# A change to a kernel

A Trainium2 kernel in raw Bass. Each change is traced through the code before it is run; then its result is given, and at the end why.

## The inputs

From the reference program:

~~~python
kernel_name = 'mk_xattn_ffn_d4_seqx_r8_a59b2f'
~~~

The reference program's inputs, by name, type and shape:

~~~text
x: float32 [32, 128, 128]
ctx_1024: float32 [32, 128, 128]
L0_xattn_Wg: float32 [128, 8]
L0_xattn_bg: float32 [8]
L0_xattn_W1: float32 [8, 128, 512]
L0_xattn_b1: float32 [8, 512]
L0_xattn_W2: float32 [8, 512, 128]
L0_xattn_b2: float32 [8, 128]
L0_ffn_centroids: float32 [8, 128]
L0_ffn_routing_bias: float32 [8]
L0_ffn_Wfc_r: float32 [8, 512, 128]
L0_ffn_Wproj_r: float32 [8, 128, 512]
L0_ffn_Wfc_sh: float32 [2, 512, 128]
L0_ffn_Wproj_sh: float32 [2, 128, 512]
L1_xattn_Wq: float32 [128, 128]
L1_xattn_bq: float32 [128]
L1_xattn_Wk: float32 [128, 128]
L1_xattn_bk: float32 [128]
L1_xattn_Wv: float32 [128, 128]
L1_xattn_bv: float32 [128]
L1_xattn_Wo: float32 [128, 128]
L1_xattn_bo: float32 [128]
L1_ffn_gate_w: float32 [8, 128]
L1_ffn_fc1_w: float32 [8, 512, 128]
L1_ffn_fc1_b: float32 [8, 1, 512]
L1_ffn_fc2_w: float32 [8, 512, 128]
L1_ffn_fc2_b: float32 [8, 1, 128]
L2_xattn_w_concat: float32 [128, 128]
L2_ffn_weight: float32 [128, 128]
L2_ffn_bias: float32 [128]
L3_xattn_Wq: float32 [16, 128, 8]
L3_xattn_Wk: float32 [16, 128, 8]
L3_xattn_Wv: float32 [16, 128, 8]
L3_xattn_Wo: float32 [128, 128]
L3_ffn_router_w: float32 [32, 128]
L3_ffn_router_bias: float32 [32]
L3_ffn_gate_w: float32 [32, 128, 128]
L3_ffn_up_w: float32 [32, 128, 128]
L3_ffn_down_w: float32 [32, 128, 128]
L3_ffn_sgate_w: float32 [512, 128]
L3_ffn_sup_w: float32 [512, 128]
L3_ffn_sdown_w: float32 [128, 512]
~~~

## The kernel

This version passes the check below. Parts that the changes do not touch are left out, as marked.

~~~python
from contextlib import ExitStack
import numpy as np
import concourse.bass as bass
from concourse import mybir
F32 = mybir.dt.float32
F32R = mybir.dt.float32r
BF16 = mybir.dt.bfloat16
F16 = mybir.dt.float16
FP8 = mybir.dt.float8e4
U32 = mybir.dt.uint32
ALU = mybir.AluOpType
ACT = mybir.ActivationFunctionType
AX = mybir.AxisListType
D = 128
TILES = 32
N = TILES * D
CH = 512
CHUNKS = N // CH
TPC = CH // D
PAIRS = CHUNKS // 2
EPS = 1e-5
EP = 40
# ... lines 23 to 28 stand in the diff
BIG = 1e30
class Counter:
    def __init__(self, sem, base, per, slots):
        self.sem, self.base, self.per, self.slots = sem, base, per, slots
        self.credit = per * slots
    def done(self, i):
        return i * self.per + (self.base + self.per * (1 + self.slots))
    def free(self, i):
        return i * self.per + (self.base + self.per)
class Chain:
    def __init__(self, sem):
        self.sem, self.count = sem, 0
# ... lines 41 to 44 left out
class Core:
    def __init__(self, nc, ctx):
        self.nc, self.ctx, self.counters, self.chains = nc, ctx, {}, {}
        self.passed = ctx.enter_context(nc.semaphore("s_passed"))
    def sb(self, name, shape, dt=F32, ctx=None):
        return (ctx or self.ctx).enter_context(self.nc.sbuf_tensor(name, shape, dt))
    def ps(self, name, ctx, shape=(128, CH), dt=F32):
        return ctx.enter_context(self.nc.psum_tensor(name, list(shape), dt))
    def counter(self, name, items, per=1, slots=2):
        if name not in self.counters:
            self.counters[name] = [self.ctx.enter_context(self.nc.semaphore(f"s_{name}")), 0]
        sem, base = self.counters[name]
        self.counters[name][1] += (items + slots) * per
        return Counter(sem, base, per, slots)
# ... lines 59 to 62 left out
def cols(i, n=CH):
    return bass.ds(i * n, n)
def mm3(pe, out, ah, al, bh, bl, start=True, stop=True):
    pe.matmul(out, ah, bh, start=start, stop=False)
    pe.matmul(out, ah, bl, start=False, stop=False)
    return pe.matmul(out, al, bh, start=False, stop=stop)
def spread(ap, n):
    return ap.unsqueeze(2).to_broadcast([ap.shape[0], ap.shape[1], n])
class Weights:
    def __init__(self, k, name, kind, w_dram, ctx):
        self.columns = 3 * D if kind == "swiglu" else 8 * D
# ... lines 74 to 87 left out
        there, high, both = self.fetched[0], self.first_high, self.first_split
# ... lines 89 to 95 left out
def make_select(k, pool):
# ... lines 97 to 99 left out
    for part in range(3):
        made(pool, pool.affine_select(out=sel, in_=sel, compare_op=ALU.not_equal, fill=1.0,
                                      base=-EP * part, pattern=[[-1, MAXE], [0, D]], channel_multiplier=1))
def setup_phase(k, x, ctxT, router_w, router_b, logits):
    nc = k.nc
    with ExitStack() as here:
        stage = k.sb("ctx_stage", [128, 2, CH], F32, here)
# ... lines 107 to 109 left out
        loaded = k.counter("loaded", 4, 16)
# ... lines 111 to 118 left out
        def _(sp):
            sp.nop().then_inc(loaded.sem, loaded.credit)
            for a in arrived:
                sp.nop().then_inc(a.sem, a.credit)
            sp.dma_start(wr[:], router_w).then_inc(loaded.sem, 16)
            sp.dma_start(br[:], router_b.partition_broadcast(128)).then_inc(loaded.sem, 16)
            with sp.Fori(0, PAIRS) as it:
                for u in range(2):
                    c = it * 2 + u
                    sp.wait_ge(low.sem, low.free(c))
                    sp.sem_inc(k.passed, 1)
                    sp.wait_ge(scored.sem, scored.free(c))
                    sp.sem_inc(k.passed, 1)
                    sp.dma_start(stage[:, u], ctxT[:, cols(c)]).then_inc(arrived[u].sem, 16)
            sp.dma_start(k.X[:, :N // 2], x[:, :N // 2]).then_inc(loaded.sem, 16)
            sp.dma_start(k.X[:, N // 2:], x[:, N // 2:]).then_inc(loaded.sem, 16)
            sp.wait_ge(loaded.sem, loaded.done(3))
# ... lines 136 to 142 left out
        def _(dve):
            for s in (high, low, kept):
                dve.nop().then_inc(s.sem, s.credit)
            dve.wait_ge(loaded.sem, loaded.done(1))
            with dve.Fori(0, PAIRS) as it:
                for u in range(2):
                    c = it * 2 + u
                    dve.wait_ge(arrived[u].sem, arrived[u].done(it))
                    hi, lo = (k.context[:, cols(c, TPC), part, :] for part in range(2))
                    tok = stage[:, u].rearrange("p (t q) -> p t q", q=D)
                    dve.tensor_copy(hi, tok).then_inc(high.sem, 1)
                    dve.wait_ge(high.sem, high.done(c))
                    dve.tensor_tensor(lo, tok, hi.bitcast(F32), ALU.subtract).then_inc(low.sem, 1)
                    dve.wait_ge(scored.sem, scored.done(c))
                    dve.tensor_tensor(
                        logits[:, cols(c, TPC * 8)].rearrange("p (t e) -> p t e", e=8),
                        ps[u][:, :TPC * 8].rearrange("p (t e) -> p t e", e=8),
                        br[:].unsqueeze(1).to_broadcast([128, TPC, 8]), ALU.add).then_inc(kept.sem, 1)
        @block.tensor
        def _(pe):
            pe.nop().then_inc(scored.sem, scored.credit)
            pe.wait_ge(loaded.sem, loaded.done(1))
            with pe.Fori(0, PAIRS) as it:
                for u in range(2):
# ... lines 167 to 169 left out
                    for t in range(TPC):
# ... lines 171 to 173 left out
def norm_phase(k, name, add_y=False, add_xn=False, router=None, quant=None, new_select=False,
               weights=None):
    nc = k.nc
    with ExitStack() as here:
        ystage = k.sb(f"{name}_ystage", [128, 2, CH], F32, here)
        bst = k.sb(f"{name}_bst", [128, 2, TPC, 6], F32, here)
        agg = k.sb(f"{name}_agg", [128, 2, TPC, 2], F32, here)
# ... lines 181 to 184 left out
        xn = k.sb(f"{name}_xn", [128, 4, TPC, D], F32, here)
        xs = k.sb(f"{name}_xs", [128, 2, CH], F32, here)
# ... lines 187 to 198 left out
        normed = k.counter("normed", CHUNKS, slots=4)
        turned = k.counter("turned", CHUNKS, slots=4)
# ... lines 201 to 206 left out
        xn_added = k.counter("xn_added", CHUNKS, slots=4) if add_xn else None
# ... lines 208 to 210 left out
        if router:
# ... lines 212 to 214 left out
            n_loads = 1 if br_dram is None else 2
        if quant:
# ... lines 217 to 222 left out
            x8 = k.sb(f"{name}_x8", [128, 2, CH], FP8, here)
            x16 = k.sb(f"{name}_x16", [128, 2, CH], F16, here)
            o16 = k.sb(f"{name}_o16", [128, 2, CH], F16, here)
        loaded = k.counter("loaded", n_loads, 16) if n_loads else None
# ... lines 227 to 231 left out
        if n_loads:
            @block.sync
            def _(sp):
                sp.nop().then_inc(loaded.sem, loaded.credit)
                if router:
                    sp.dma_start(wr[:], wr_dram).then_inc(loaded.sem, 16)
                    if br_dram is not None:
                        sp.dma_start(br[:], br_dram.partition_broadcast(128)).then_inc(loaded.sem, 16)
                if quant:
                    sp.dma_start(wf[:], w_dram).then_inc(loaded.sem, 16)
                    sp.dma_start(bq[:], b_dram).then_inc(loaded.sem, 16)
                sp.wait_ge(loaded.sem, loaded.done(n_loads - 1))
        @block.scalar
        def _(act):
# ... lines 246 to 248 left out
            if add_y:
                with act.Fori(0, PAIRS) as it:
                    for u in range(2):
                        c = it * 2 + u
                        act.wait_ge(returned.sem, returned.free(c))
                        act.sem_inc(k.passed, 1)
                        act.activation(ystage[:, u], k.Y[:, cols(c)], ACT.Copy).then_inc(staged.sem, 1)
            act.wait_ge(var_eps.sem, var_eps.done(0))
            act.activation(std[:], var[:], ACT.Sqrt).then_inc(rooted.sem, 1)
            with act.Fori(0, PAIRS) as it:
                for u in range(2):
# ... lines 260 to 265 left out
                    if not quant:
                        act.sem_inc(k.passed, 1)
                        act.activation(k.xn[:, 0, cols(c)], psb[u][:], ACT.Copy).then_inc(high.sem, 1)
# ... lines 269 to 275 left out
        def _(pe):
# ... lines 277 to 287 left out
            if n_loads:
                pe.wait_ge(loaded.sem, loaded.done(n_loads - 1))
# ... lines 290 to 331 left out
        def _(dve):
# ... lines 333 to 335 left out
            if n_loads:
                dve.wait_ge(loaded.sem, loaded.done(n_loads - 1))
# ... lines 338 to 344 left out
            with dve.Fori(0, PAIRS) as it:
                chunks = [(u, it * 2 + u) for u in range(2)]
                if add_y:
                    for u, c in chunks:
                        dve.wait_ge(returned.sem, returned.done(c))
                        dve.tensor_tensor(k.X[:, cols(c)], k.X[:, cols(c)], psa[u][:], ALU.add).then_inc(added.sem, 1)
                for u, c in chunks:
# ... lines 352 to 354 left out
                    dve.sem_inc(k.passed, 1)
# ... lines 356 to 358 left out
                for u, c in chunks:
                    dve.wait_ge(stats.sem, stats.done(c))
                    dve.wait_ge(kept_mv.sem, kept_mv.free(c))
                    dve.sem_inc(k.passed, 1)
# ... lines 363 to 386 left out
            def split(i, w):
                chunks = [(u, i * 4 + (2 * w + u)) for u in range(2)]
                for u, c in chunks:
                    dve.wait_ge(taken.sem, taken.done(c))
                    if quant:
                        dve.sem_inc(k.passed, 1)
# ... lines 393 to 395 left out
                        dve.sem_inc(k.passed, 1)
# ... lines 397 to 401 left out
                if quant:
                    for u, c in chunks:
                        dve.wait_ge(rounded.sem, rounded.done(c))
                        dve.tensor_scalar(k.Y[:, cols(c)], o16[:, u], bq[:], None, ALU.add).then_inc(kept.sem, 1)
                if router:
                    for u, c in chunks:
                        dve.wait_ge(scored.sem, scored.done(c))
                        out = logits[:, cols(c, TPC * E)]
                        if br_dram is None:
                            dve.tensor_copy(out, psl[u][:, :TPC * E]).then_inc(kept.sem, 1)
# ... lines 412 to 424 left out
def finish_phase(k, out):
    nc = k.nc
    with ExitStack() as here:
# ... lines 428 to 435 left out
        def _(act):
            act.nop().then_inc(staged.sem, staged.credit)
            with act.Fori(0, PAIRS) as it:
                for u in range(2):
                    c = it * 2 + u
                    act.wait_ge(returned.sem, returned.free(c))
                    act.sem_inc(k.passed, 1)
                    act.activation(ystage[:, u], k.Y[:, cols(c)], ACT.Copy).then_inc(staged.sem, 1)
# ... lines 444 to 455 left out
        def _(dve):
            dve.nop().then_inc(added.sem, added.credit)
            with dve.Fori(0, PAIRS) as it:
                for u in range(2):
                    c = it * 2 + u
                    dve.wait_ge(returned.sem, returned.done(c))
                    dve.tensor_tensor(k.X[:, cols(c)], k.X[:, cols(c)], psa[u][:], ALU.add).then_inc(added.sem, 1)
        @block.sync
        def _(sp):
            sp.nop().then_inc(stored.sem, stored.credit)
            with sp.Fori(0, PAIRS) as it:
                for u in range(2):
                    c = it * 2 + u
                    sp.wait_ge(added.sem, added.done(c))
                    sp.sem_inc(k.passed, 1)
                    sp.dma_start(out[:, cols(c)], k.X[:, cols(c)]).then_inc(stored.sem, 16)
            sp.wait_ge(stored.sem, stored.done(CHUNKS - 1))
def route_phase(k, name, E, top, logits, rule, shared=0, bias=None, cap=None, weights=None):
    nc = k.nc
    W = TILES * E
    with ExitStack() as here:
# ... lines 477 to 486 left out
        loaded = k.counter("loaded", 1, 16) if bias is not None else None
# ... lines 488 to 495 left out
        ready = k.counter("rev_ready", 1)
# ... lines 497 to 509 left out
        def _(sp):
            if bias is not None:
                sp.nop().then_inc(loaded.sem, loaded.credit)
                sp.dma_start(br[:], bias.partition_broadcast(128)).then_inc(loaded.sem, 16)
                sp.wait_ge(loaded.sem, loaded.done(0))
# ... lines 515 to 517 left out
        def _(pool):
            pool.nop().then_inc(ready.sem, ready.credit)
# ... lines 520 to 529 left out
            pool.nop().then_inc(ready.sem, 1)
# ... lines 531 to 545 left out
        def _(pe):
            for s in (pturned, counted):
                pe.nop().then_inc(s.sem, s.credit)
            if cap is not None:
                pe.wait_ge(ready.sem, ready.done(0))
# ... lines 551 to 554 left out
            flat = parts[:].rearrange("p t s e -> p (t s e)")
# ... lines 556 to 564 left out
        def _(dve):
            for s in (shifted, split, pkept, masks_ready):
                dve.nop().then_inc(s.sem, s.credit)
            if bias is not None:
                dve.wait_ge(loaded.sem, loaded.done(0))
# ... lines 570 to 585 left out
            dve.wait_ge(ready.sem, ready.done(0))
# ... lines 587 to 609 left out
            if cap is not None:
# ... lines 611 to 614 left out
                src, dst, s = total[0], total[1], E
                while s < top * W:
                    link(dve, dve.tensor_copy(dst[:, :s], src[:, :s]))
                    link(dve, dve.tensor_tensor(dst[:, s:], src[:, s:], src[:, :top * W - s], ALU.add))
                    src, dst, s = dst, src, 2 * s
# ... lines 620 to 630 left out
            with dve.Fori(0, PAIRS) as it:
                for u in range(2):
                    c = it * 2 + u
                    dve.wait_ge(pturned.sem, pturned.done(c))
                    dve.tensor_copy(k.combT[:, cols(c)], psc[u][:3 * EP, :]).then_inc(pkept.sem, 1)
# ... lines 636 to 638 left out
def moe_phase(k, name, E, kind, weights, b1_dram=None, b2_dram=None):
# ... lines 640 to 644 left out
    Q = WC // 4
    HB = CH if glu else 2 * CH
# ... lines 647 to 649 left out
    half = E // 2
    steps = E * CHUNKS
    with ExitStack() as here:
# ... lines 653 to 665 left out
        loaded = k.counter("loaded", 2 if b1_dram is not None else 0, 16)
        arrived = [k.counter(f"arrived{v}", half, 16) for v in range(2)]
        whigh = k.counter("w_high", 4 * E, slots=8)
        wsplit = k.counter("w_split", 4 * E, slots=8)
# ... lines 670 to 674 left out
        second = k.counter("second_product", steps, slots=RH)
# ... lines 676 to 681 left out
        def sweep(eng, step):
            with eng.Fori(0, half - 1) as i:
                for j in range(STEPS):
                    step(i, j, False)
            for j in range(STEPS):
                step(half - 1, j, True)
# ... lines 688 to 692 left out
        def _(sp):
            sp.nop().then_inc(loaded.sem, loaded.credit)
            for a in arrived:
                sp.nop().then_inc(a.sem, a.credit)
            if b1_dram is not None:
                sp.dma_start(b1[:], b1_dram).then_inc(loaded.sem, 16)
                sp.dma_start(b2[:], b2_dram).then_inc(loaded.sem, 16)
# ... lines 700 to 702 left out
            with sp.Fori(0, half - 1) as i:
                for v in range(2):
                    sp.wait_ge(wsplit.sem, wsplit.free(i * 8 + (4 * v + 11)))
                    sp.sem_inc(k.passed, 1)
                    sp.dma_start(raw[:, v], w_dram[:, bass.ds(i * (2 * WC) + (v + 2) * WC, WC)]) \
                        .then_inc(arrived[v].sem, 16)
        @block.gpsimd
        def _(pool):
            for s in (whigh, wsplit, summed):
                pool.nop().then_inc(s.sem, s.credit)
            def split(i, v, q):
                n = i * 8 + (4 * v + q)
                part = slice(q * Q, q * Q + Q)
                pool.tensor_scalar(wh[:, v % 2, part], raw[:, v % 2, part], 1.0, None, ALU.mult) \
                    .then_inc(whigh.sem, 1)
                pool.wait_ge(whigh.sem, whigh.done(n))
                pool.tensor_tensor(wl[:, v % 2, part], raw[:, v % 2, part],
                                              wh[:, v % 2, part].bitcast(F32), ALU.subtract).then_inc(wsplit.sem, 1)
# ... lines 721 to 725 left out
            def step(i, j, last):
                c, v = j % CHUNKS, j // CHUNKS
                if 1 <= c <= 4 and not (last and v == 1):
                    if c == 1:
# ... lines 730 to 734 left out
                        pool.sem_inc(k.passed, 1)
# ... lines 736 to 739 left out
                pool.tensor_tensor(k.Y[:, c * CH:c * CH + CH], k.Y[:, c * CH:c * CH + CH], yt[:, j % 2],
# ... lines 741 to 743 left out
        def _(pe):
            for s in (first, second, bcast):
                pe.nop().then_inc(s.sem, s.credit)
            def up(i, j):
                c, v = j % CHUNKS, (j // CHUNKS) % 2
                t = i * STEPS + j
                xh, xl = (k.xn[:, part, c * CH:c * CH + CH] for part in range(2))
                if c == 0:
                    pe.wait_ge(wsplit.sem, wsplit.done(i * 8 + (4 * (j // CHUNKS) + 3)))
                for p in range(PER):
# ... lines 754 to 758 left out
                    for f in range(2):
                        w = slice((2 * p + f) * D, (2 * p + f) * D + D)
                        last = mm3(pe, bank[:, f * CH:f * CH + CH], wh[:, v, w], wl[:, v, w], xh, xl)
                    last.then_inc(first.sem, 1)
            def down(i, j):
# ... lines 764 to 766 left out
                pe.matmul(psc[j % 2][:], k.select[:3 * EP, bass.ds(i * (2 * D) + v * D, D)],
                                    k.combT[:, c * CH:c * CH + CH], start=True, stop=True).then_inc(bcast.sem, 1)
                pe.wait_ge(weighed.sem, weighed.free(t))
                for p in range(PER):
                    pe.wait_ge(hsplit.sem, hsplit.done(i * (PER * STEPS) + (PER * j + p)))
                    for f in range(2 if PER == 2 else 1):
                        n = 2 * p + f
                        w = slice(W1 + n * D, W1 + n * D + D)
                        h = slice(n * CH, n * CH + CH)
                        last = mm3(pe, psy[j % 2][:], wh[:, v, w], wl[:, v, w], hh[:, j % RH, h], hl[:, j % RH, h],
# ... lines 777 to 788 left out
        def _(act):
            for s in (shared, gated) + ((hhigh,) if glu else (hidden,)):
                act.nop().then_inc(s.sem, s.credit)
            if b1_dram is not None:
                act.wait_ge(loaded.sem, loaded.done(1))
            def front(i, j):
                t = i * STEPS + j
                if glu:
                    act.wait_ge(first.sem, first.done(t))
                    act.wait_ge(hidden.sem, hidden.free(t))
                    act.activation(gate[:, j % 2], psu[j % 2][:, :CH], func).then_inc(gated.sem, 1)
                    return
                for p in range(PER):
# ... lines 802 to 804 left out
                    act.sem_inc(k.passed, 1)
                    for f in range(2):
                        b = b1[:, bass.ds(i * (2 * FT) + (j // CHUNKS) * FT + 2 * p + f, 1)] if b1_dram is not None \
                            else 0.0
                        last = act.activation(hf[:, p, f * CH:f * CH + CH], psu[p][:, f * CH:f * CH + CH], func, bias=b)
# ... lines 810 to 834 left out
        def _(dve):
# ... lines 836 to 838 left out
            if b1_dram is not None:
                dve.wait_ge(loaded.sem, loaded.done(1))
            def front(i, j):
                t = i * STEPS + j
                if glu:
                    dve.wait_ge(gated.sem, gated.done(t))
                    dve.wait_ge(hsplit.sem, hsplit.free(t))
                    dve.tensor_tensor(hf[:, j % 2], gate[:, j % 2], psu[j % 2][:, CH:], ALU.mult) \
                        .then_inc(hidden.sem, 1)
                    return
                for p in range(PER):
                    n = i * (PER * STEPS) + (PER * j + p)
                    part = slice(p * HB, p * HB + HB)
                    dve.wait_ge(hidden.sem, hidden.done(n))
                    dve.wait_ge(second.sem, second.free(t))
                    dve.tensor_copy(hh[:, j % RH, part], hf[:, p]).then_inc(hhigh.sem, 1)
                    dve.wait_ge(hhigh.sem, hhigh.done(n))
                    dve.tensor_tensor(hl[:, j % RH, part], hf[:, p], hh[:, j % RH, part].bitcast(F32),
# ... lines 857 to 862 left out
            def weigh(i, j):
# ... lines 864 to 867 left out
                if b1_dram is not None:
                    dve.scalar_tensor_tensor(yt[:, j % 2], psy[j % 2][:],
                                                         b2[:, bass.ds(i * 2 + j // CHUNKS, 1)], share[:, j % 2],
# ... lines 871 to 886 left out
def attention_phase(k, name, kind, w_q=None, w_k=None, w_v=None, w_o=None, b_q=None, b_k=None, b_v=None, b_o=None,
                    ctx_tok=None):
    nc = k.nc
    stable = kind == "stablemax"
    project = w_q is not None
    scale = float(np.float32(1.0) / np.float32(np.sqrt(np.float32(HD))))
    BPC = TPC
# ... lines 894 to 902 stand in the diff
        vtmp = k.sb(f"{name}_vtmp", [128, CH], F32, here)
        rot = k.sb(f"{name}_rot", [128, 2, CH], F32, here)
        rs = k.sb(f"{name}_rs", [128, 2, HEADS], F32, here)
        ost = k.sb(f"{name}_ost", [128, 2, D], F32, here)
        ot = k.sb(f"{name}_ot", [128, 2, D], F32, here)
        wo = k.sb(f"{name}_wo", [D, D], F32, here)
        prob = k.Y[:].rearrange("p (s g c) -> p s g c", s=2, g=GROUPS)
        expd = k.scratch[:].rearrange("p (g c) -> p g c", g=GROUPS)
        if project:
# ... lines 912 to 914 left out
        if stable:
            ptmp = k.scratch[:, 2 * CH:3 * CH]
            bias = k.sb(f"{name}_bias", [128, 3], F32, here)
            bo = k.scratch[:, 3 * CH:3 * CH + D]
        else:
            mx = k.sb(f"{name}_mx", [128, 2, 4], F32, here)
        pss = [k.ps(f"{name}_pss{g}", here) for g in range(NB)]
        pst = [] if stable else [k.ps(f"{name}_pst{g}", here) for g in range(2)]
        pso = [k.ps(f"{name}_pso{u}", here) for u in range(2)]
        psm = k.ps(f"{name}_psm", here)
# ... lines 925 to 936 stand in the diff
        tmp_high = k.counter("piece_high", 2 * CHUNKS * project, slots=1)
        mov_ready = k.counter("mov_ready", CHUNKS * project, slots=1)
        stat_ready = k.counter("stat_ready", CHUNKS * project)
        v_taken = k.counter("v_taken", CHUNKS * (not project), slots=1)
        score = k.counter("score", GROUPS * TILES, slots=32)
        curve = k.counter("curve", GROUPS * TILES)
        shift = k.counter("shift", GROUPS * TILES)
        exped = k.counter("exped", GROUPS * TILES)
        tposed = k.counter("tposed", GROUPS * TILES * (not stable), slots=4)
        probs = k.counter("probs", GROUPS * TILES, slots=NB)
        values = k.counter("values", TILES, slots=8)
        padded = k.counter("padded", 2 * TILES, slots=16)
        octets = k.counter("octets", TILES, slots=1)
# ... lines 950 to 956 left out
        xadded = k.counter("xadded", TILES, slots=1)
        bo_added = k.counter("bo_added", int(stable))
        block = here.enter_context(nc.Block())
        def sweep(eng, chunk_piece, scores, item, after_first=None):
            for q in range(4):
                chunk_piece(0, 0, q)
            for g in range(GROUPS):
# ... lines 964 to 966 left out
            def body(i, last):
                for j in range(BODY):
                    if not (last and j >= BPC):
                        chunk_piece(i, 1 + j // BPC, j % BPC)
                    item(i, j, not (last and j == BODY - 1))
            with eng.Fori(0, CHUNKS // 2 - 1) as i:
                body(i, False)
            body(CHUNKS // 2 - 1, True)
        def chunk(i, u):
# ... lines 976 to 986 stand in the diff
                    sp.dma_start(wraw[:, n * D:n * D + D], w).then_inc(loaded.sem, 16)
            if stable:
                for n, b in enumerate((b_q, b_k, b_v)):
# ... lines 990 to 996 stand in the diff
                    c = chunk(i, u)
# ... lines 998 to 1025 stand in the diff
            pool.nop().then_inc(bo_added.sem, bo_added.credit)
            pool.nop().then_inc(padded.sem, padded.credit)
# ... lines 1028 to 1035 stand in the diff
                                                k.X[:].rearrange("p (t d) -> p t d", d=D),
                                                bo.unsqueeze(1).to_broadcast([128, TILES, D]), ALU.add) \
                                                    .then_inc(bo_added.sem, 1)
            with pool.Fori(0, CHUNKS // 2) as i:
                for j in range(BODY):
                    u, b = j // BPC, j % BPC
                    if b == 0:
                        if project:
# ... lines 1044 to 1046 left out
                    for o in range(2):
                        if o == 0:
                            pool.wait_ge(octets.sem, octets.free(i * BODY + j))
                        else:
                            pool.wait_ge(values.sem, values.free(i * BODY + (j + 7)))
                        pool.sem_inc(k.passed, 1)
                        pool.tensor_copy(vpad[:, o, :, 0:HD],
                                                    vx[:, u, b, o * OCT * HD:(o + 1) * OCT * HD]
                                                    .rearrange("p (h d) -> p h d", h=OCT)).then_inc(padded.sem, 1)
        order = (0, 1) if stable else (1, 0)
        @block.tensor
        def _(pe):
# ... lines 1059 to 1065 stand in the diff
            def chunk_piece(i, u, q):
                if not project:
                    return
                c = chunk(i, u)
                n = i * 8 + (4 * u + q)
                pe.wait_ge(piece_out.sem, piece_out.free(n))
                if q == 3:
                    pe.wait_ge(piece_out.sem, piece_out.done(i * 8 + (4 * u + 2)))
                    for t in range(TPC):
# ... lines 1075 to 1078 left out
                w = slice(w * D, w * D + D)
                if q < 2 and order[q] == 0:
                    xh, xl = (k.xn[:, part, cols(c)] for part in range(2))
                else:
                    xh, xl = (k.context[:, cols(c, TPC), part, :] for part in range(2))
                mm3(pe, psm[:], wh[:, w], wl[:, w], xh, xl).then_inc(pieces.sem, 1)
# ... lines 1085 to 1099 stand in the diff
                pe.wait_ge(probs.sem, probs.free(n))
                for h in range(4):
                    last = pe.transpose(pst[g % 2][:, D * h:D * h + D], expd[:, g, D * h:D * h + D], k.ident[:])
                last.then_inc(tposed.sem, 1)
            def times_v(i, j, g):
                n = batch(i, j)
                if g % 2 == 0:
                    pe.wait_ge(padded.sem, padded.done(i * (2 * BODY) + (2 * j + g // 2)))
# ... lines 1108 to 1117 left out
                if g == GROUPS - 1:
# ... lines 1119 to 1132 left out
            def item(i, j, more):
                for g in range(GROUPS):
# ... lines 1135 to 1146 left out
                times_v(i, j, GROUPS - 1)
                if j == BODY - 1:
# ... lines 1149 to 1153 left out
        def _(act):
            for s in (exped, rawtaken, otaken) + ((curve,) if stable else (probs,)):
                act.nop().then_inc(s.sem, s.credit)
            if stable:
                nc.scalar.preload_act_table_set("natural_log_exp_and_others")
                act.wait_ge(loaded.sem, loaded.done(n_loads - 1))
            def chunk_piece(i, u, q):
                if q != 2 or not project:
# ... lines 1162 to 1169 left out
            def scores(i, j, g):
                n = group(i, j, g)
                act.wait_ge(shift.sem, shift.done(n))
                if stable:
                    act.wait_ge(probs.sem, probs.free(i * (BODY * GROUPS) + (j * GROUPS + g + 2)))
# ... lines 1175 to 1188 left out
            def item(i, j, more):
                for g in range(GROUPS):
                    if g == 0 and j > 0:
                        take_raw(i, j - 1)
                    if not stable:
                        act.wait_ge(tposed.sem, tposed.done(group(i, j, g)))
                        act.wait_ge(values.sem, values.free(i * BODY + (j + 6)))
# ... lines 1196 to 1200 left out
                if j == BODY - 1:
                    take_raw(i, j)
                    take(i, j)
            sweep(act, chunk_piece, scores, item)
        @block.vector
        def _(dve):
            for s in (wh_done, wl_done, piece_out, tmp_high, mov_ready, stat_ready, v_taken, shift, inverse,
# ... lines 1208 to 1215 stand in the diff
                dve.wait_ge(wh_done.sem, wh_done.done(0))
                dve.tensor_tensor(wl[:], wraw, wh[:].bitcast(F32), ALU.subtract).then_inc(wl_done.sem, 1)
                dve.wait_ge(wl_done.sem, wl_done.done(0))
            def chunk_piece(i, u, q):
                c = chunk(i, u)
                n = i * 8 + (4 * u + q)
                if q == 2:
                    return
                if q == 3:
                    dve.wait_ge(padded.sem, padded.free(i * (4 * BPC) + (2 * u * BPC + 7)))
                    if project:
                        dve.wait_ge(pieces.sem, pieces.done(n))
                        src = psm[:]
                    else:
                        dve.wait_ge(v_in.sem, v_in.done(c))
                        src = vtmp[:]
                    ins = dve.tensor_copy(vx[:, u % 2], src.rearrange("p (b d) -> p b d", b=BPC))
                    ins.then_inc((piece_out if project else v_taken).sem, 1)
                    return
                if not project:
# ... lines 1236 to 1248 stand in the diff
                        dve.wait_ge(stat_ready.sem, stat_ready.free(i * 2 + (u + 1)))
                    else:
                        dve.wait_ge(mov_ready.sem, mov_ready.done(c))
                    dve.tensor_scalar(ptmp, psm[:], bias[:, q:q + 1], scale if q == 0 else 1.0,
# ... lines 1253 to 1259 stand in the diff
                dve.tensor_tensor(lo, src, hi.bitcast(F32), ALU.subtract).then_inc(ready.sem, 1)
                if not stable:
                    dve.wait_ge(ready.sem, ready.done(c))
                    dve.nop().then_inc(piece_out.sem, 1)
            def front(i, j, g):
                n = group(i, j, g)
                dve.wait_ge(score.sem, score.done(n))
                if stable:
                    dve.wait_ge(curve.sem, curve.free(n))
                    dve.tensor_scalar(rot[:, g % 2], pss[g][:], -1.0, 0.0, ALU.mult, ALU.max).then_inc(shift.sem, 1)
                    return
                s3 = pss[g % 2][:].rearrange("p (h q) -> p h q", h=4)
# ... lines 1272 to 1277 left out
            def back(i, j, g):
                dve.wait_ge(exped.sem, exped.done(group(i, j, g)))
                dve.wait_ge(values.sem, values.free(i * BODY + (j + 6)))
                dve.scalar_tensor_tensor(prob[:, j % 2, g], pss[g][:], 0.0, expd[:, g % 2],
                                                   ALU.max, ALU.add).then_inc(probs.sem, 1)
            def scores(i, j, g):
# ... lines 1284 to 1286 left out
                elif stable and j > 0:
                    back(i, j - 1, GROUPS - 1)
            def normalise(i, j):
# ... lines 1290 to 1293 left out
                dve.reciprocal(rs[:, j % 2], o[:, :, HD]).then_inc(inverse.sem, 1)
                dve.wait_ge(inverse.sem, inverse.done(n))
                dve.wait_ge(oturned.sem, oturned.free(n))
                dve.tensor_tensor(ost[:, j % 2].rearrange("p (h d) -> p h d", d=HD), o[:, :, :HD],
                                            spread(rs[:, j % 2], HD), ALU.mult).then_inc(onorm.sem, 1)
            def add(i, j):
                n = batch(i, j)
                dve.wait_ge(oproj.sem, oproj.done(n))
                dve.tensor_tensor(k.X[:, cols(n, D)], k.X[:, cols(n, D)], psr[:, D:2 * D], ALU.add) \
                    .then_inc(xadded.sem, 1)
            def item(i, j, more):
                if stable and not more:
                    back(i, j, GROUPS - 1)
                for g in range(GROUPS):
# ... lines 1308 to 1313 left out
                if j == BODY - 1:
# ... lines 1315 to 1320 left out
def network(nc, a, out):
    with ExitStack() as ctx:
        k = Core(nc, ctx)
        k.X = k.sb("X", [128, N])
        k.Y = k.sb("Y", [128, N])
        k.xn = k.sb("xn", [128, 2, N], F32R)
        k.context = k.sb("context", [128, TILES, 2, D], F32R)
        k.scratch = k.sb("scratch", [128, N // 2])
        k.combT = k.scratch[:].bitcast(BF16)[:3 * EP, :]
# ... lines 1330 to 1335 stand in the diff
        route_phase(k, "r0", 8, 2, logits(8), "logits")
        with ExitStack() as here:
            w = Weights(k, "m0", "relu", a["L0x_w"], here)
            norm_phase(k, "n0", new_select=True, weights=w)
            moe_phase(k, "m0", 8, "relu", w, a["L0x_b1"], a["L0x_b2"])
        norm_phase(k, "n1", add_y=True, add_xn=True, router=(a["L0f_cT"], None, 8, logits(8)))
# ... lines 1342 to 1348 left out
        with ExitStack() as here:
            w = Weights(k, "m3", "relu", a["L1f_w"], here)
            route_phase(k, "r3", 8, 2, logits(8), "softmax", cap=2 * N // 8, weights=w)
# ... lines 1352 to 1363 left out
def _lay_out(v):
    v = {n: np.asarray(a) for n, a in v.items()}
    def tokens(x):
        return x.reshape(TILES, D, D).transpose(1, 0, 2).reshape(D, N)
# ... lines 1368 to 1387 left out
    laid = {
        "x": tokens(v["x"]), "ctxT": v["ctx_1024"].reshape(N, D).T, "ctx_tok": tokens(v["ctx_1024"]),
# ... lines 1390 to 1405 left out
def kernel(**inputs):
# ... lines 1407 to 1410 left out
    aps = {n[3:]: nc.dram_tensor(n, a.shape, mybir.dt.from_np(a.dtype), kind="ExternalInput").ap()
           for n, a in arrays.items()}
    out = nc.dram_tensor("out_x", (D, N), F32, kind="ExternalOutput").ap()
# ... lines 1414 to 1417 left out
~~~

## The check

Each version is built for the chip and then run in the instruction-level simulator with its race detector on. The run must end, and the outputs must be finite and agree with the reference within bounds. A version can fail by a data race, a semaphore race, a deadlock, NaN or inf, wrong values, a read of memory that it has not written, or a refusal by the build. The simulator fills memory that was never written with NaN and refuses most reads of bytes that still belong to an earlier tile.

## Change 1, to the kernel above

~~~diff
--- before.py
+++ after.py
@@ -23,6 +23,7 @@
 MAXE = 36
 HEADS = 16
 HD = D // HEADS
+PIECES = 3
 GROUPS = HEADS // 4
 OCT = 8
 HR = D // OCT
@@ -894,9 +895,10 @@
     BODY = 2 * BPC
     NB = GROUPS if stable else 2
     with ExitStack() as here:
-        stat = k.sb(f"{name}_stat", [128, 2, 2, CH], F32R, here)
-        mov = k.sb(f"{name}_mov", [128, BPC, 2, D], F32R, here) if project else None
-        ring = k.sb(f"{name}_ring", [128, 2, 2, 2, HEADS, D], F32R, here)
+        flat = k.sb(f"{name}_flat", [128, 2, CH], F32R, here) if project else None
+        mov = k.sb(f"{name}_mov", [128, 2, CH], F32R, here) if project else None
+        stat = k.sb(f"{name}_stat", [128, 2, GROUPS, CH], F32R, here)
+        ring = k.sb(f"{name}_ring", [128, 2, GROUPS, 4, 2 * D], F32R, here)
         vx = k.sb(f"{name}_vx", [128, 2, BPC, HEADS * HD], F32, here)
         vpad = k.select[:].bitcast(F32).rearrange("p (o h w) -> p o h w", o=2, h=OCT)
         oraw = k.sb(f"{name}_oraw", [128, 2, 2 * D], F32, here)
@@ -925,12 +927,14 @@
         psr = k.ps(f"{name}_psr", here)
         n_loads = (5 if stable else 1) + (3 if project else 0)
         loaded = k.counter("loaded", n_loads, 16)
-        masked = [k.counter(f"masked{s}", CHUNKS, 16 * HEADS, slots=1) for s in range(2)]
-        stat_in = [k.counter(f"stat_in{u}", CHUNKS // 2 * (not project), 16, slots=1) for u in range(2)]
+        masked = [k.counter(f"masked{s}", CHUNKS, 16 * 4 * PIECES, slots=1) for s in range(2)]
+        stat_in = [k.counter(f"stat_in{u}", CHUNKS // 2, 16 * PIECES, slots=1) for u in range(2)]
+        mov_out = k.counter("mov_out", CHUNKS, 16 * (1 if project else 2), slots=1)
+        stat_out = k.counter("stat_out", CHUNKS, 16, slots=1)
         v_in = k.counter("v_in", CHUNKS * (not project), 16, slots=1)
         wh_done = k.counter("proj_w_high", int(project))
         wl_done = k.counter("proj_w_low", int(project))
-        zeroed = k.counter("zeroed", 3)
+        zeroed = k.counter("zeroed", 4)
         half_zeroed = k.counter("half_zeroed", 1)
         pieces = k.counter("piece_product", 4 * CHUNKS * project, slots=1)
         piece_out = k.counter("piece_taken", 4 * CHUNKS * project, slots=1)
@@ -976,11 +980,14 @@
             return i * 2 + u
         def batch(i, j):
             return i * BODY + j
+        mov_rows, stat_rows = k.mov_rows, k.stat_rows
+        by_head = mov_rows.rearrange("(g r i) c -> r i g c", r=4, i=HD)
+        by_group = stat_rows.rearrange("(g x) c -> x g c", x=4 * HD)
         def group(i, j, g):
             return i * (BODY * GROUPS) + (j * GROUPS + g)
         @block.sync
         def _(sp):
-            for s in [loaded, v_in] + stat_in + masked:
+            for s in [loaded, v_in, mov_out, stat_out] + stat_in + masked:
                 sp.nop().then_inc(s.sem, s.credit)
             if project:
                 for n, w in enumerate((w_q, w_k, w_v)):
@@ -990,7 +997,7 @@
                     sp.dma_start(bias[:, n:n + 1], b).then_inc(loaded.sem, 16)
                 sp.dma_start(bo, b_o.partition_broadcast(128)).then_inc(loaded.sem, 16)
             sp.dma_start(wo[:], w_o).then_inc(loaded.sem, 16)
-            sp.wait_ge(zeroed.sem, zeroed.done(2))
+            sp.wait_ge(zeroed.sem, zeroed.done(3))
             sp.wait_ge(half_zeroed.sem, half_zeroed.done(0))
             with sp.Fori(0, CHUNKS // 2) as i:
                 for u in range(2):
@@ -998,28 +1005,43 @@
                     if project:
                         sp.wait_ge(mov_ready.sem, mov_ready.done(c))
                         sp.sem_inc(k.passed, 1)
-                        src = mov
+                        sp.dma_start(mov_rows[:, cols(c, 2 * CH)], mov[:].rearrange("p s q -> p (s q)").bitcast(F32)) \
+                            .then_inc(mov_out.sem, 16)
+                        sp.wait_ge(stat_ready.sem, stat_ready.done(c))
+                        sp.sem_inc(k.passed, 1)
+                        sp.dma_start(stat_rows[:, cols(c, 2 * CH)], flat[:].rearrange("p s q -> p (s q)").bitcast(F32)) \
+                            .then_inc(stat_out.sem, 16)
                     else:
-                        sp.wait_ge(score.sem, score.free(i * (2 * GROUPS * BPC) + (u * GROUPS * BPC + 15)))
-                        sp.sem_inc(k.passed, 1)
-                        sp.dma_start(stat[:, u].bitcast(F32), k.xn[:, :, cols(c)].bitcast(F32)) \
-                            .then_inc(stat_in[u].sem, 16)
+                        for part in range(2):
+                            sp.dma_start(mov_rows[:, bass.ds(c * (2 * CH) + part * CH, CH)]
+                                         .rearrange("p (t q) -> p t q", q=D),
+                                         k.context[:, cols(c, TPC), part, :].bitcast(F32)).then_inc(mov_out.sem, 16)
+                        sp.dma_start(stat_rows[:, cols(c, 2 * CH)].rearrange("p (s q) -> p s q", s=2),
+                                     k.xn[:, :, cols(c)].bitcast(F32)).then_inc(stat_out.sem, 16)
                         sp.wait_ge(v_taken.sem, v_taken.free(c))
                         sp.sem_inc(k.passed, 1)
                         sp.dma_start(vtmp[:], ctx_tok[:, cols(c)]).then_inc(v_in.sem, 16)
-                        src = None
+                    sp.wait_ge(mov_out.sem, mov_out.done(c))
+                    sp.sem_inc(k.passed, 1)
                     for half in range(2):
                         sp.wait_ge(score.sem, score.free(i * (4 * 8) + ((2 * u + half) * 8 + 23)))
                         sp.sem_inc(k.passed, 1)
-                        for h in range(HEADS):
-                            rows = slice(h * HD, h * HD + HD)
-                            if src is None:
-                                rows_in = k.context[rows, bass.ds(c * BPC + 2 * half, 2), :, :]
-                            else:
-                                rows_in = mov[rows, 2 * half:2 * half + 2, :, :]
-                            sp.dma_start(ring[rows, half, :, :, h, :].rearrange("p b s q -> p (b s) q").bitcast(F32),
-                                         rows_in.rearrange("p b s q -> p (b s) q").bitcast(F32)
-                                         ).then_inc(masked[half].sem, 16)
+                        for piece, part in enumerate((0, 1, 0)):
+                            for h in range(4):
+                                row = 4 * HD * piece + HD * h
+                                tok = bass.ds(c * (2 * CH) + part * CH + 2 * D * half, 2 * D)
+                                sp.dma_start(ring[row:row + HD, half, :, h, :].bitcast(F32),
+                                             by_head[h][:, :, tok]).then_inc(masked[half].sem, 16)
+                        if half == 0:
+                            sp.wait_ge(stat_out.sem, stat_out.done(c))
+                            sp.sem_inc(k.passed, 1)
+                            sp.wait_ge(score.sem, score.free(i * (2 * GROUPS * BPC) + (u * GROUPS * BPC + 15)))
+                            sp.sem_inc(k.passed, 1)
+                            for piece, part in enumerate((0, 0, 1)):
+                                row = 4 * HD * piece
+                                sp.dma_start(stat[row:row + 4 * HD, u].bitcast(F32),
+                                             by_group[:, :, bass.ds(c * (2 * CH) + part * CH, CH)]) \
+                                    .then_inc(stat_in[u].sem, 16)
         @block.gpsimd
         def _(pool):
             pool.nop().then_inc(zeroed.sem, zeroed.credit)
@@ -1028,8 +1050,11 @@
             pool.memset(vpad.rearrange("p o h w -> p (o h w)"), 0.0).then_inc(zeroed.sem, 1)
             pool.wait_ge(zeroed.sem, zeroed.done(0))
             pool.memset(vpad[:, :, :, HD:HD + 1], 1.0).then_inc(zeroed.sem, 1)
-            pool.memset(ring[:, 0].rearrange("p b l h q -> p (b l h q)").bitcast(F32), 0.0).then_inc(zeroed.sem, 1)
+            pool.memset(ring[:, 0].rearrange("p g h q -> p (g h q)").bitcast(F32), 0.0).then_inc(zeroed.sem, 1)
             pool.wait_ge(zeroed.sem, zeroed.done(2))
+            pool.memset(stat[4 * HD * PIECES:].rearrange("p s g q -> p (s g q)").bitcast(F32), 0.0) \
+                .then_inc(zeroed.sem, 1)
+            pool.wait_ge(zeroed.sem, zeroed.done(3))
             if stable:
                 pool.wait_ge(loaded.sem, loaded.done(n_loads - 1))
                 pool.tensor_tensor(k.X[:].rearrange("p (t d) -> p t d", d=D),
@@ -1059,7 +1084,7 @@
             for s in (pieces, score, tposed, octets, values, rawturned, oturned, oproj):
                 pe.nop().then_inc(s.sem, s.credit)
             pe.wait_ge(loaded.sem, loaded.done(n_loads - 1))
-            pe.wait_ge(zeroed.sem, zeroed.done(2))
+            pe.wait_ge(zeroed.sem, zeroed.done(3))
             pe.wait_ge(half_zeroed.sem, half_zeroed.done(0))
             if project:
                 pe.wait_ge(wl_done.sem, wl_done.done(0))
@@ -1085,15 +1110,12 @@
             def scores(i, j, g):
                 u, b, half = (j // BPC) % 2, j % BPC, (j // 2) % 2
                 if g == 0:
-                    if project:
-                        pe.wait_ge(stat_ready.sem, stat_ready.done(i * 2 + j // BPC))
-                    else:
-                        pe.wait_ge(stat_in[u].sem, stat_in[u].done(i + j // BODY))
+                    pe.wait_ge(stat_in[u].sem, stat_in[u].done(i + j // BODY))
                     pe.wait_ge(masked[half].sem, masked[half].done(i * 2 + j // BPC))
                 pe.wait_ge((probs if stable else shift).sem, (probs if stable else shift).free(group(i, j, g)))
                 a = slice(b * D, b * D + D)
-                m = ring[:, half, b % 2, :, 4 * g:4 * g + 4, :].rearrange("p l h q -> p l (h q)")
-                mm3(pe, pss[g % NB][:], stat[:, u, 0, a], stat[:, u, 1, a], m[:, 0], m[:, 1]).then_inc(score.sem, 1)
+                pe.matmul(pss[g % NB][:], stat[:, u, g, a], ring[:, half, g, :, D * (b % 2):D * (b % 2) + D],
+                                    start=True, stop=True).then_inc(score.sem, 1)
             def tpose(i, j, g):
                 n = group(i, j, g)
                 pe.wait_ge(exped.sem, exped.done(n))
@@ -1208,8 +1230,7 @@
                       onorm, xadded) + ((probs,) if stable else (curve,)):
                 dve.nop().then_inc(s.sem, s.credit)
             dve.nop().then_inc(half_zeroed.sem, half_zeroed.credit)
-            dve.memset(ring[:, 1].rearrange("p b l h q -> p (b l h q)").bitcast(F32), 0.0) \
-                .then_inc(half_zeroed.sem, 1)
+            dve.memset(ring[:, 1].rearrange("p g h q -> p (g h q)").bitcast(F32), 0.0).then_inc(half_zeroed.sem, 1)
             dve.wait_ge(loaded.sem, loaded.done(n_loads - 1))
             if project:
                 dve.tensor_copy(wh[:], wraw).then_inc(wh_done.sem, 1)
@@ -1236,13 +1257,11 @@
                     return
                 dve.wait_ge(pieces.sem, pieces.done(n))
                 if q == 0:
-                    for m in masked:
-                        dve.wait_ge(m.sem, m.free(c))
-                    hi, lo, ready = mov[:, :, 0, :], mov[:, :, 1, :], mov_ready
+                    dve.wait_ge(mov_out.sem, mov_out.free(c))
+                    hi, lo, ready = mov[:, 0], mov[:, 1], mov_ready
                 else:
-                    dve.wait_ge(score.sem, score.free(i * (2 * GROUPS * BPC) + (u * GROUPS * BPC + 15)))
-                    hi, lo = (stat[:, u % 2, part].rearrange("p (t q) -> p t q", q=D) for part in range(2))
-                    ready = stat_ready
+                    dve.wait_ge(stat_out.sem, stat_out.free(c))
+                    hi, lo, ready = flat[:, 0], flat[:, 1], stat_ready
                 src = psm[:]
                 if stable:
                     if q == 0:
@@ -1253,7 +1272,6 @@
                                                     ALU.add, ALU.mult).then_inc(piece_out.sem, 1)
                     dve.wait_ge(piece_out.sem, piece_out.done(n))
                     src = ptmp
-                src = src.rearrange("p (t q) -> p t q", q=D)
                 m = i * 4 + (2 * u + q)
                 dve.tensor_copy(hi, src).then_inc(tmp_high.sem, 1)
                 dve.wait_ge(tmp_high.sem, tmp_high.done(m))
@@ -1330,6 +1348,8 @@
         k.select = k.sb("select", [128, MAXE * D], BF16)
         k.ident = k.sb("ident", [D, D])
         k.identb = k.sb("identb", [D, D], BF16)
+        k.mov_rows, k.stat_rows = (nc.dram_tensor(f"{s}_rows", (128, 2 * N), F32, kind="Internal").ap()
+                                   for s in ("mov", "stat"))
         def logits(E):
             return k.scratch[:, :TILES * E]
         setup_phase(k, a["x"], a["ctxT"], a["L0x_Wg"], a["L0x_bg"], logits(8))
~~~

### Trace

1. Hunks in order.
- `PIECES = 3`; HD = 8, GROUPS = 4, so `4 * HD * PIECES` = 96.
- New `flat` [128,2,512]; `mov` [128,2,512], `stat` [128,2,4,512], `ring` [128,2,4,4,256].
- Counters: `masked` per 192, `stat_in` per 48 with 4 items always, new `mov_out` (16 or 32) and `stat_out` (16), `zeroed` 4 items.
- DRAM views `by_head`, `by_group`.
- SP credits `mov_out` and `stat_out`, and waits `zeroed.done(3)`.
- SP loop: stores to `mov_rows` and `stat_rows`, 12 loads per `ring` half, 3 loads per `stat` slot.
- Pool: `ring[:, 0]` memset reshaped, new memset of `stat[96:]`.
- PE waits `zeroed.done(3)`; `scores` always waits `stat_in`; one matmul into `pss` replaces `mm3`.
- DVE: `ring[:, 1]` memset reshaped; pieces go to `mov` and `flat` behind `mov_out.free`, `stat_out.free`; the `src` rearrange goes.
- Two internal DRAM tensors (128, 8192).

2. Space per partition. Before: `stat` 8 KiB, `mov` 4, `ring` 64, total 76. After: `flat` 4, `mov` 4, `stat` 16, `ring` 32, total 56. SBUF shrinks and PSUM is untouched. Two semaphores are added; the total cannot be formed.

3. Do counts match increments? `masked`: 3 pieces × 4 heads × 16 = 192. `stat_in[u]`: 3 × 16 = 48, once per `i`, 4 trips. `mov_out`: one DMA when `project` (16), two otherwise (32). `stat_out`: one DMA, 16, on both branches. `zeroed`: credit 2, then vpad, ones, ring, stat; `done(3)` = base + 6, met only by the last memset. Each counter ends at `(items + slots) * per`, so a later phase starts from the right base even where `mov_out`'s `per` differs.

4. Does the single matmul give the `mm3` sum? `by_group` maps row 32g + x of `stat_rows` to `stat[32·piece + x, u, g]`. `by_head[h]` maps row 32g + 8h + i of `mov_rows` to `ring[32·piece + 8h + i, half, g, h]`. For g = 2, h = 3, piece 1: partitions 56..63 of `ring` hold features 88..95, and partitions 56..63 of `stat` (x = 24..31) hold features 88..95 too. Parts are (0,0,1) for `stat` and (0,1,0) for `ring`: hi·hi, hi·lo, lo·hi, the three terms of `mm3(ah, al, bh, bl)` with a = `stat`. In column block h every row outside head h keeps its memset zero, so only that head contributes.

5. Token indices. `tok` starts at 1024c + 512·part + 256·half, length 256. PE takes `D * (b % 2)` within `half = (j // 2) % 2`. For j = 0: tokens 0..127; j = 3: half 1, offset 128, tokens 384..511, equal to `a` for b = 3. Largest case c = 7, part 1, half 1: 7168 + 512 + 256 + 256 = 8192, the row's end. The stores place hi at 1024c and lo at 1024c + 512 on both branches. `psm[:]`, `ptmp`, `mov[:, 0]` and `flat[:, 0]` are all [128,512], which is why the rearrange can go.

6. Is anything read unwritten? The matmul contracts 128 partitions. `stat` rows 0..95 come from the three loads, all g and all 512 columns of slot u. Rows 96..127 come from the new memset over both slots. `ring` is zeroed whole by pool and DVE; SP and PE wait `zeroed.done(3)` and `half_zeroed.done(0)` first. No NaN × 0 product arises in the padding. On pool, the new memset sits between `zeroed.done(2)` and `zeroed.done(3)`, starts at partition 96, and targets SBUF.

7. DRAM write then read. The Trainium skill, "DMA: Bandwidth & Descriptors", states that a DMA reading what another wrote must be issued after the first one's full completion count. `sp.wait_ge(mov_out.sem, mov_out.done(c))` precedes the `ring` loads and `sp.wait_ge(stat_out.sem, stat_out.done(c))` precedes the `stat` loads. With `project`, `mov_out.done(0)` = base + 32, credit plus one store; `done(7)` = base + 144. Otherwise `done(0)` = base + 64, which needs both stores. Chunk c + 1's stores may overlap chunk c's half 1 loads in time, on columns from 1024(c + 1) up, so no byte is shared. Across phases, PE has waited on the last `masked` and `stat_in` values before the block ends.

8. Can a later DMA fill an earlier wait, as that page warns? SP issues store c + 1 only after passing both `done(c)` waits. DVE's `mov_out.free(c)` = base + 16(c + 1) means c stores landed, and store c cannot be in flight since it needs `mov_ready.done(c)`, raised by DVE afterwards. `stat_out.free(c)` works alike through `stat_ready.done(c)`. Those two waits also protect `mov` and `flat` from overwrite, replacing the removed `masked.free` and `score.free` waits, since the store is now their only reader.

9. Overwrite of `stat` and `ring`. `score` has credit 32, so `free(n)` means n − 31 scores complete. For `stat`: n = 16c + 15, so 16c − 16 scores, all of chunk c − 2, the last user of slot u. c = 0 and 1 pass on credit; c = 2 needs 16; c = 7 needs 96. For `ring`: n = 16c + 8·half + 23, so 16c − 8 (half 0) and 16c (half 1); c = 3 needs 40 and 48, covering chunk 2's batches 0–1 and 0–3. PE issued those scores after its `stat_in` and `masked` waits, so these semaphores never carry two rounds in flight. PE's index `i + j // BODY` gives slot 0, round i + 1 at j = 8, chunk 2i + 2.

10. Is there a new cycle? SP now waits `stat_ready.done(c)` before any `ring` load of chunk c. Piece q = 1 of chunk c is made at batch 1 of chunk c − 1, after item 0. The body of PE's `item` is left out; with `j` reaching BODY, scores run at most one batch ahead. Those scores need only chunk c − 1's loads, all issued in SP's previous trip. Within trip c, half 0 and `stat` are issued before the half 1 wait for 16c scores, and those scores belong to chunk c − 1. In the prologue `chunk_piece(0, 0, q)` runs for all q before `scores`, and `free(0)` passes on credit. In the last trip no pieces follow chunk 7. Every wait points to an earlier chunk or an earlier line.

11. Legality. The matmul output is 512 fp32, one bank, with `start=True, stop=True`; the moving operand is [128,4,128] with steps 256 and 1 inside the partition. All DMAs are F32 to F32 through `bitcast`, so SP performs no cast. SBUF sides take partitions from dim 0 only: [8,4,256] and [32,4,512], matching the DRAM views, with a contiguous last dimension. The g step across rows is on the DRAM side. On register use for the dynamic offsets the Trainium skill does not say.

12. Weighing. No fault was found in counts, indices, padding, ordering or space. The riskiest new access is the DRAM round trip, closed by `mov_out.done(c)` and `stat_out.done(c)`; next is the `stat` reload, closed by `score.free(... + 15)`. What remains is a build limit that cannot be summed. The forecast is a pass.

Verdict before the run: it passes the check (chance of passing: 82 in 100).

### Result

The version passed the check.

## Why change 1 passed

A near version failed with a data race:

~~~text
RaceCondition: Serialization hazard (Pool instruction with Q7 core 6 writing SBUF partitions 96-111 then Pool instruction with Q7 core 0 writing SBUF partitions 96-111): the earlier instruction is Pool instruction #319 and engine Pool is only synchronized with Pool instructions through #317 when the current instruction issues; two Q7 cores both reading, or both writing, the same 16 SBUF partitions at the same time can corrupt data and hang the Pool engine (seen on trn2 hardware). Make the Pool engine wait for the earlier instruction's completion before it issues the current one.
Earlier instruction:
[cut]
~~~

From that version to this one:

~~~diff
--- before.py
+++ after.py
@@ -1023,4 +1023,5 @@
                         sp.dma_start(vtmp[:], ctx_tok[:, cols(c)]).then_inc(v_in.sem, 16)
                     sp.wait_ge(mov_out.sem, mov_out.done(c))
+                    sp.sem_inc(k.passed, 1)
                     for half in range(2):
                         sp.wait_ge(score.sem, score.free(i * (4 * 8) + ((2 * u + half) * 8 + 23)))
@@ -1034,4 +1035,5 @@
                         if half == 0:
                             sp.wait_ge(stat_out.sem, stat_out.done(c))
+                            sp.sem_inc(k.passed, 1)
                             sp.wait_ge(score.sem, score.free(i * (2 * GROUPS * BPC) + (u * GROUPS * BPC + 15)))
                             sp.sem_inc(k.passed, 1)
@@ -1050,4 +1052,5 @@
             pool.memset(vpad[:, :, :, HD:HD + 1], 1.0).then_inc(zeroed.sem, 1)
             pool.memset(ring[:, 0].rearrange("p g h q -> p (g h q)").bitcast(F32), 0.0).then_inc(zeroed.sem, 1)
+            pool.wait_ge(zeroed.sem, zeroed.done(2))
             pool.memset(stat[4 * HD * PIECES:].rearrange("p s g q -> p (s g q)").bitcast(F32), 0.0) \
                 .then_inc(zeroed.sem, 1)
~~~

The riskiest place was the new `pool.memset(stat[4 * HD * PIECES:]...)`, which starts at partition 96 and directly follows the `ring[:, 0]` memset over all 128 partitions. The line between them, `pool.wait_ge(zeroed.sem, zeroed.done(2))`, keeps it right. It needs base + 5, the credit of 2 plus three memsets, so the `ring` memset has completed. The line already stood after that memset in the passing kernel; the change put the new memset behind it.

The near version lacks this wait; the other two lines it lacks are `sp.sem_inc(k.passed, 1)` on SP, not on Pool. Its message reports Q7 core 6, then Q7 core 0, writing partitions 96-111, with Pool synchronized only through #317 and the earlier instruction #319. These are likely the `ring` and `stat` memsets, with `zeroed.done(0)` as the last wait passed.

The deciding rule comes from the message: two Q7 cores must not write the same 16 partitions at once. Here that applies although `ring` and `stat` share no byte. The Trainium skill, "GPSIMD Engine Reference", warns that consecutive Pool instructions are no barrier between cores. Behaviour on the chip: not run.

The trace in hindsight. Step 8 calls the store the only reader of `mov` and `flat`, but DVE itself also reads their `hi` half in `dve.tensor_tensor(lo, src, hi.bitcast(F32), ALU.subtract)`, before it raises `ready`, so nothing breaks. Step 6 touched the deciding line, noting that the memset "sits between `zeroed.done(2)` and `zeroed.done(3)`, starts at partition 96", but it never asked what the first wait prevents. Step 12 therefore ranked the DRAM round trip as riskiest and left out the Pool hazard that the near version met. Steps 3 to 9 recount correctly: 192, 48, base + 6, base + 144, 96, 40 and 48. Step 10 rested on the left-out body of PE's `item` and a guess that scores run one batch ahead; the run ended, so no cycle arose. The build accepted the semaphore total and the dynamic offsets left open in steps 2 and 11.

To carry over. When a change adds a Pool write that starts at a partition other than 0 next to one that starts at partition 0 and covers the same partitions, check that a Pool wait that covers the earlier instruction's completion, or an explicit Pool drain, stands between them, even if the two write different tensors.
